# Overlapping of the expert weight loads and of the scatter-index preparation in the routed FFN phase

A Trainium2 kernel in raw Bass, reviewed for correctness before it was run.

## The reference

~~~python
import numpy as np
import jax
import jax.numpy as jnp
def _softmax(x, axis=-1):
    return jax.nn.softmax(x, axis=axis)
def _gelu(x):
    return jax.nn.gelu(x, approximate=True)
def _silu(x):
    return jax.nn.silu(x)
def _sigmoid(x):
    return jax.nn.sigmoid(x)
def _layernorm(x, axis=-1, eps=1e-05):
    m = jnp.mean(x, axis=axis, keepdims=True)
    v = jnp.var(x, axis=axis, keepdims=True)
    return (x - m) / jnp.sqrt(v + eps)
def _scatter_add(tgt, idx, src, axis=0):
    return tgt.at[idx].add(src)
def _segment_sum(src, seg, n):
    return jax.ops.segment_sum(src, seg, n)
kernel_name = 'mk_xattn_ffn_d1_seqx_r4_84ec20'
def setup_inputs(seed: int=0):
    np.random.seed(seed)
    _w = jnp.asarray
    def _rec_inputs():
        import jax
        import jax.numpy as jnp
        _rk = jax.random.key(seed)
        x = -0.0003929 + 0.9999 * jax.random.normal(jax.random.fold_in(_rk, 1), (32, 112, 512), jnp.float32)
        _lenS = 112 - jax.random.randint(jax.random.fold_in(_rk, 7), (32,), 0, max(1, 112 // 4) + 1, jnp.int32)
        _lenS2 = 375 - jax.random.randint(jax.random.fold_in(_rk, 8), (32,), 0, max(1, 375 // 4) + 1, jnp.int32)
        _ctx_2048P = jax.random.normal(jax.random.fold_in(_rk, 11), (32, 16, 512), jnp.float32)
        _ctx_2048c = jax.random.dirichlet(jax.random.fold_in(_rk, 511), 0.3 * jnp.ones((16,), jnp.float32), (32, 375))
        _ctx_2048t = jnp.einsum('bsk,bkd->bsd', _ctx_2048c, _ctx_2048P)
        _ctx_2048t = _ctx_2048t * jax.lax.rsqrt(jnp.mean(jnp.square(_ctx_2048t)) + 1e-12) * 0.953939
        ctx_2048 = -0.000514642 + 1.00011 * (_ctx_2048t + 0.3 * jax.random.normal(jax.random.fold_in(_rk, 611), (32, 375, 512), jnp.float32))
        _validS = jnp.arange(112)[None, :] < _lenS[:, None]
        _validS2 = jnp.arange(375)[None, :] < _lenS2[:, None]
        _causal = jnp.tril(jnp.ones((112, 112), dtype=bool))
        mask_BxSxS2_ff0 = jnp.where(jnp.ones((32, 112, 375), dtype=bool), 0.0, -1000000000.0).astype(jnp.float32)
        return (x, ctx_2048, mask_BxSxS2_ff0)
    x, ctx_2048, mask_BxSxS2_ff0 = _rec_inputs()
    def _L0_xattn_setup():
        import jax, jax.numpy as jnp
        import numpy as np
        NUM_HEADS = 16
        EPS = 1e-08
        def _dyn_quant(x):
            s = jnp.maximum(jnp.max(jnp.abs(x), axis=-1, keepdims=True) / 127.0, EPS)
            q = jnp.clip(jnp.round(x / s), -127.0, 127.0)
            return (q, s)
        def _quant_weight(w):
            s = jnp.maximum(jnp.max(jnp.abs(w), axis=1, keepdims=True) / 127.0, EPS)
            q = jnp.clip(jnp.round(w / s), -127.0, 127.0)
            return (q, s)
        def _w8a8_linear(x, w, b):
            qx, sx = _dyn_quant(x)
            qw, sw = _quant_weight(w)
            y = jnp.einsum('bnc,oc->bno', qx, qw) * (sx * sw[:, 0])
            return y + b
        key = jax.random.key(seed)
        ks = jax.random.split(key, 9)
        B, N, L, C = (2, 1024, 128, 512)
        sc = 0.02
        return {'x': jax.random.normal(ks[0], (B, N, C), jnp.float32), 'cond': jax.random.normal(ks[1], (B, L, C), jnp.float32), 'mask': jnp.zeros((B, N, L), jnp.float32), 'wq': jax.random.normal(ks[2], (C, C), jnp.float32) * sc, 'bq': jnp.zeros((C,), jnp.float32), 'wk': jax.random.normal(ks[3], (C, C), jnp.float32) * sc, 'bk': jnp.zeros((C,), jnp.float32), 'wv': jax.random.normal(ks[4], (C, C), jnp.float32) * sc, 'bv': jnp.zeros((C,), jnp.float32), 'wo': jax.random.normal(ks[5], (C, C), jnp.float32) * sc, 'bo': jnp.zeros((C,), jnp.float32)}
    _L0_xattn_all = _L0_xattn_setup()
    _L0_xattn_in = {k: v for k, v in _L0_xattn_all.items() if k in ('wq', 'bq', 'wk', 'bk', 'wv', 'bv', 'wo', 'bo')}
    del _L0_xattn_all
    def _L0_ffn_setup():
        import jax, jax.numpy as jnp
        import numpy as np
        from jax import lax
        TOP_K = 2
        NORM_TOPK = True
        W_SCALE = 0.02
        key = jax.random.key(seed)
        k1, k2, k3, k4 = jax.random.split(key, 4)
        B, S, D = (4, 512, 512)
        E, H = (8, 352)
        x = jax.random.normal(k1, (B, S, D), dtype=jnp.float32)
        gate_up_proj = jax.random.normal(k2, (E, 2 * H, D), dtype=jnp.float32) * W_SCALE
        down_proj = jax.random.normal(k3, (E, D, H), dtype=jnp.float32) * W_SCALE
        router_w = jax.random.normal(k4, (E, D), dtype=jnp.float32) * W_SCALE
        return {'x': x, 'gate_up_proj': gate_up_proj, 'down_proj': down_proj, 'router_w': router_w}
    _L0_ffn_all = _L0_ffn_setup()
    _L0_ffn_in = {k: v for k, v in _L0_ffn_all.items() if k in ('gate_up_proj', 'down_proj', 'router_w')}
    del _L0_ffn_all
    return {'x': x, 'ctx_2048': ctx_2048, 'mask_BxSxS2_ff0': mask_BxSxS2_ff0, 'L0_xattn_wq': _L0_xattn_in['wq'], 'L0_xattn_bq': _L0_xattn_in['bq'], 'L0_xattn_wk': _L0_xattn_in['wk'], 'L0_xattn_bk': _L0_xattn_in['bk'], 'L0_xattn_wv': _L0_xattn_in['wv'], 'L0_xattn_bv': _L0_xattn_in['bv'], 'L0_xattn_wo': _L0_xattn_in['wo'], 'L0_xattn_bo': _L0_xattn_in['bo'], 'L0_ffn_gate_up_proj': _L0_ffn_in['gate_up_proj'], 'L0_ffn_down_proj': _L0_ffn_in['down_proj'], 'L0_ffn_router_w': _L0_ffn_in['router_w']}
def reference(x, ctx_2048, mask_BxSxS2_ff0, L0_xattn_wq, L0_xattn_bq, L0_xattn_wk, L0_xattn_bk, L0_xattn_wv, L0_xattn_bv, L0_xattn_wo, L0_xattn_bo, L0_ffn_gate_up_proj, L0_ffn_down_proj, L0_ffn_router_w):
    import jax
    import jax.numpy as jnp
    def _L0_xattn_ref(x, cond, mask, wq, bq, wk, bk, wv, bv, wo, bo):
        import jax, jax.numpy as jnp
        import numpy as np
        NUM_HEADS = 16
        EPS = 1e-08
        def _dyn_quant(x):
            s = jnp.maximum(jnp.max(jnp.abs(x), axis=-1, keepdims=True) / 127.0, EPS)
            q = jnp.clip(jnp.round(x / s), -127.0, 127.0)
            return (q, s)
        def _quant_weight(w):
            s = jnp.maximum(jnp.max(jnp.abs(w), axis=1, keepdims=True) / 127.0, EPS)
            q = jnp.clip(jnp.round(w / s), -127.0, 127.0)
            return (q, s)
        def _w8a8_linear(x, w, b):
            qx, sx = _dyn_quant(x)
            qw, sw = _quant_weight(w)
            y = jnp.einsum('bnc,oc->bno', qx, qw) * (sx * sw[:, 0])
            return y + b
        B, N, C = x.shape
        L = cond.shape[1]
        H = NUM_HEADS
        D = C // H
        inv_sqrt_d = np.float32(1.0 / np.sqrt(D))
        q = _w8a8_linear(x, wq, bq).reshape(B, N, H, D).transpose(0, 2, 1, 3)
        k = (cond @ wk.T + bk).reshape(B, L, H, D).transpose(0, 2, 1, 3)
        v = (cond @ wv.T + bv).reshape(B, L, H, D).transpose(0, 2, 1, 3)
        scores = jnp.einsum('bhnd,bhld->bhnl', q, k) * inv_sqrt_d + mask[:, None]
        attn = jax.nn.softmax(scores, axis=-1)
        o = jnp.einsum('bhnl,bhld->bhnd', attn, v)
        o = o.transpose(0, 2, 1, 3).reshape(B, N, C)
        return _w8a8_linear(o, wo, bo)
    def _L0_ffn_ref(x, gate_up_proj, down_proj, router_w):
        import jax, jax.numpy as jnp
        import numpy as np
        from jax import lax
        TOP_K = 2
        NORM_TOPK = True
        W_SCALE = 0.02
        B, S, D = x.shape
        E = gate_up_proj.shape[0]
        h = x.reshape(-1, D)
        T = h.shape[0]
        logits = h @ router_w.T
        probs = jax.nn.softmax(logits.astype(jnp.float32), axis=-1)
        vals, idx = lax.top_k(probs, TOP_K)
        if NORM_TOPK:
            vals = vals / vals.sum(axis=-1, keepdims=True)
        combine = jnp.zeros((T, E), dtype=probs.dtype)
        combine = combine.at[jnp.arange(T)[:, None], idx].add(vals)
        def step(acc, per_expert):
            gup, dp, cw = per_expert
            gate, up = jnp.split(h @ gup.T, 2, axis=-1)
            y = jax.nn.silu(gate) * up @ dp.T
            return (acc + cw[:, None].astype(acc.dtype) * y, None)
        out, _ = lax.scan(step, jnp.zeros_like(h), (gate_up_proj, down_proj, combine.T))
        return out.reshape(B, S, D)
    x = x + _L0_xattn_ref(_layernorm(x, axis=-1), ctx_2048, mask_BxSxS2_ff0, L0_xattn_wq, L0_xattn_bq, L0_xattn_wk, L0_xattn_bk, L0_xattn_wv, L0_xattn_bv, L0_xattn_wo, L0_xattn_bo)
    x = x + _L0_ffn_ref(_layernorm(x, axis=-1), L0_ffn_gate_up_proj, L0_ffn_down_proj, L0_ffn_router_w)
    return x
_drawn_inputs = setup_inputs
def setup_inputs(seed=0):
    import zlib
    import numpy as np
    out = dict(_drawn_inputs(seed))
    spreads = {'L0_xattn_bq': (0.0, 0.8),
     'L0_xattn_bk': (0.0, 0.8),
     'L0_xattn_bv': (0.0, 0.1),
     'L0_xattn_bo': (0.0, 0.1)}
    factors = {'L0_xattn_wq': 7.261, 'L0_xattn_wk': 7.168}
    for name, (base, spread) in spreads.items():
        noise = np.random.default_rng([zlib.crc32(name.encode()), seed]).standard_normal(out[name].shape)
        drawn = base * np.exp(spread * noise) if base else spread * noise
        out[name] = jnp.asarray(drawn.astype(out[name].dtype))
    for name, factor in factors.items():
        out[name] = (out[name] * factor).astype(out[name].dtype)
    return out
~~~

## The kernel before

This version passed the check below.

Parts that the change does not touch are left out, as marked.

~~~python
import concourse.bass as bass
from concourse import mybir
from contextlib import ExitStack
F32 = mybir.dt.float32
F32R = mybir.dt.float32r
BF16 = mybir.dt.bfloat16
I32 = mybir.dt.int32
ALU = mybir.AluOpType
ACT = mybir.ActivationFunctionType
AX = mybir.AxisListType
H = 16
QMAX = 127.0
QEPS = 1e-8
LN_EPS = 1e-5
ROUND = 12582912.0
BIG = 3.0e38
QUARTER = 32
def attention(nc, W, x, ctx_t, mask, wq, wk_t, wv_t, wo, bq, bk, bv, bo, router_t, x1, h2):
    B, N, C = x.shape
    L = ctx_t.shape[2]
    LP = L + L % 2
    KT = C // 128
    G4 = H // 4
    LT = 3
    LC = L // LT
    assert L == LT * LC and LC <= 128 and N <= 112 and C == 512
    UNITS = KT + LT
    GH = 8
    DS, RING_T = 4, 2 * GH
    KDMAS, QDMAS = 12, 12
    with ExitStack() as ctx:
        sb = lambda name, shape, dt=F32: ctx.enter_context(nc.sbuf_tensor(name, shape, dt))
        sem = lambda name: ctx.enter_context(nc.semaphore(name))
        bank = lambda name: ctx.enter_context(nc.psum_tensor(name, [128, 512], F32))
# ... lines 35 to 74 left out
        WG, WD = W["gate_up_flat"].shape[1] // B, W["down_flat"].shape[1] // B
# ... lines 76 to 112 left out
        LOOP_OFFSET = 0
# ... lines 114 to 714 left out
                    if h == 15 and has_m and not late:
                        need(pe, o_out, 3 * m + 2)
                        for t in range(KT):
                            mm = pe.matmul(misc[0:N, :], o_int_t[:, t, :], W["wo_int"][:, t, :], start=(t == 0), stop=(t == KT - 1))
                        mm.then_inc(o_made, 1)
                    if h == 2 and has_m:
                        values(m, par + 1, 1)
                    if h == (11 if last else 10) and has_a:
                        values(it, par, 0)
            iterations(pe, body)
E = 8
SLOTS = 128
PAD_ROWS = SLOTS
def most_tiles(tokens):
    return (2 * tokens + E * (SLOTS - 1) + E - 2) // SLOTS
def route(nc, W, R, weights_by_token, pad_rows):
    N, B = W["tokens"], W["batches"]
    T, NT = N * B, R["tiles"]
    NTP = NT + NT % 2
    lg = W["logits"]
    with ExitStack() as ctx:
        sb = lambda name, shape, dt=F32: ctx.enter_context(nc.sbuf_tensor(name, shape, dt))
        sem = lambda name: ctx.enter_context(nc.semaphore(name))
        rank_ps = ctx.enter_context(nc.psum_tensor("rank_ps", [128, 512], F32))
        cols_ps = ctx.enter_context(nc.psum_tensor("cols_ps", [128, 512], F32))
        slot_ps = ctx.enter_context(nc.psum_tensor("slot_ps", [128, 512], F32))
        F16 = mybir.dt.float16
        prio = sb("prio", [128, E])
        iota = sb("iota", [128, 128])
        pad_row = sb("pad_row", [128, 1])
        at_or_after, ones16 = sb("from_here", [128, 128], BF16), sb("ones16", [128, 128], BF16)
        CONSTS = 10
        ones = sb("ones", [128, B])
        top = [sb(f"top{i}", [N, B]) for i in range(2)]
        one = [sb(f"one{i}", [N, B, E]) for i in range(2)]
        rest, work = sb("rest", [N, B, E]), sb("work", [N, B, E])
        best = sb("best", [N, B])
        gap, grown, sum2 = sb("gap", [N, B]), sb("grown", [N, B]), sb("sum2", [N, B])
        share = [sb(f"share{i}", [N, B]) for i in range(2)]
        cw, second, minus_one = sb("cw", [N, B, E]), sb("second_share", [N, B, E]), sb("minus_one", [N, B])
        cw_steps, scanned = sem("cw_steps"), sem("scanned")
        taken = sb("taken", [N, B, E], BF16)
        until = sb("until", [128, B, E])
        cnt_i, tiles, last, first = sb("cnt_i", [128, E], I32), sb("tiles", [128, E]), sb("last", [128, E]), sb("first", [128, E])
        slot = sb("slot", [N, B, E])
        at = sb("at", [N, 2, B])
        at_i, hi_i = sb("at_i", [N, 2, B], I32), sb("hi_i", [N, 2, B], I32)
        hi16, lo16, token16 = sb("hi16", [N, 2, B], F16), sb("lo16", [N, 2, B], F16), sb("token16", [N, B], F16)
        number16 = sb("number16", [128, SLOTS, B], F16)
        at_row = sb("at_row", [N, 2, SLOTS, B], F16)
        at_tile = sb("at_tile", [N, 2, NTP, B], F16)
        past = sb("past", [128, NTP, E])
        expert, place, pair = sb("expert", [128, NTP]), sb("place", [128, NTP]), sb("pair", [128, NTP])
        place_i = sb("place_i", [128, NTP], I32)
        upper, empty = sb("upper", [128, NTP]), sb("empty", [128, NTP])
        assert B % 2 == 0 and T // 2 == N * (B // 2) and T // 2 <= 2048 and SLOTS <= 2048 and NTP <= SLOTS
        consts, steps = sem("route_consts"), sem("route_steps")
        grown_done, ranked, placed, stored = sem("grown_done"), sem("ranked"), sem("placed"), sem("weights_stored")
        taken_done, zeroed, pad_written = sem("taken_done"), sem("zeroed"), sem("pad_rows_written")
        tile_made, numbered, row_made = sem("at_tile_made"), sem("at_tile_numbered"), sem("at_row_made")
        numbers_made = sem("numbers_made")
        zero = sb("zero", [128, pad_rows.shape[1]])
        block = ctx.enter_context(nc.Block())
        @block.gpsimd
        def _(pool):
            pool.iota(prio[:, :], [[-1, E]], base=E, channel_multiplier=0, allow_small_or_imprecise_dtypes=True).then_inc(consts, 1)
            pool.iota(iota[:, :], [[1, 128]], base=0, channel_multiplier=0, allow_small_or_imprecise_dtypes=True).then_inc(consts, 1)
            pool.iota(token16[:, 0:B // 2], [[N, B // 2]], base=-(T // 2), channel_multiplier=1, allow_small_or_imprecise_dtypes=True).then_inc(consts, 1)
            pool.iota(token16[:, B // 2:B], [[N, B // 2]], base=1, channel_multiplier=1, allow_small_or_imprecise_dtypes=True).then_inc(consts, 1)
            pool.iota(pad_row[:, :], [[1, 1]], base=T - T // 2, channel_multiplier=1, allow_small_or_imprecise_dtypes=True).then_inc(consts, 1)
            pool.memset(ones16[:, :], 1.0).then_inc(consts, 1)
            pool.memset(at_or_after[:, :], -1.0).then_inc(consts, 1)
            pool.memset(ones[:, :], 1.0).then_inc(consts, 1)
            pool.memset(minus_one[:, :], -1.0).then_inc(consts, 1)
            pool.wait_ge(consts, 9)
            pool.affine_select(out=at_or_after[:, :], in_=at_or_after[:, :], compare_op=ALU.is_ge, fill=0.0, base=0,
                               pattern=[[-1, 128]], channel_multiplier=1).then_inc(consts, 1)
            pool.iota(number16[:, :, :], [[1, SLOTS], [0, B]], base=0, channel_multiplier=0,
                      allow_small_or_imprecise_dtypes=True).then_inc(numbers_made, 1)
            pool.memset(zero[:, :], 0.0).then_inc(zeroed, 1)
            over_e = lambda a: a.unsqueeze(2).to_broadcast([N, B, E])
            pool.wait_ge(grown_done, 1)
            pool.tensor_scalar(sum2[:, :], grown[:, :], 1.0, 1.0, ALU.mult, ALU.add).then_inc(cw_steps, 1)
            pool.wait_ge(cw_steps, 1)
            pool.tensor_tensor(share[0][:, :], sum2[:, :], minus_one[:, :], ALU.pow).then_inc(cw_steps, 1)
            pool.wait_ge(cw_steps, 2)
            pool.tensor_tensor(share[1][:, :], grown[:, :], share[0][:, :], ALU.mult).then_inc(cw_steps, 1)
            pool.tensor_tensor(cw[:, :, :], one[0][:, :, :], over_e(share[0][:, :]), ALU.mult).then_inc(cw_steps, 1)
            pool.wait_ge(cw_steps, 3)
            pool.tensor_tensor(second[:, :, :], one[1][:, :, :], over_e(share[1][:, :]), ALU.mult).then_inc(cw_steps, 1)
            pool.wait_ge(cw_steps, 5)
            pool.tensor_tensor(cw[:, :, :], cw[:, :, :], second[:, :, :], ALU.add).then_inc(cw_steps, 1)
        @block.scalar
        def _(act):
            act.wait_ge(steps, R["gap_step"])
            act.activation(grown[:, :], gap[:, :], ACT.Exp).then_inc(grown_done, 1)
        @block.sync
        def _(sp):
            load_expert(sp, R, 0)
            sp.wait_ge(zeroed, 1)
            sp.dma_start(pad_rows, zero[:, :]).then_inc(pad_written, 16)
            sp.wait_ge(pad_written, 16)
            sp.wait_ge(cw_steps, 6)
            sp.dma_start(weights_by_token.rearrange("(b n) e -> n b e", n=N), cw[:, :, :]).then_inc(stored, 16)
            load_expert(sp, R, 1)
            sp.wait_ge(stored, 16)
        @block.tensor
        def _(pe):
            pe.wait_ge(taken_done, 1)
            pe.wait_ge(consts, CONSTS)
            flat = taken[:, :, :].rearrange("p b e -> p (b e)")
            pe.matmul(rank_ps[0:N, 0:B * E], at_or_after[0:N, 0:N], flat, start=True, stop=True).then_inc(ranked, 1)
            pe.matmul(cols_ps[:, 0:B * E], ones16[0:N, :], flat, start=True, stop=True).then_inc(ranked, 1)
            for i in range(2):
                pe.wait_ge(numbered, i + 1)
                for b in range(B):
                    if b == 0:
                        pe.wait_ge(row_made, i + 1)
                    mm = pe.matmul(slot_ps[:, 0:NTP], at_row[:, i, :, b], at_tile[:, i, :, b],
                                   start=(i == 0 and b == 0), stop=(i == 1 and b == B - 1))
            mm.then_inc(placed, 1)
        @block.vector
        def _(dve):
            count = [0]
            def link(ins):
                count[0] += 1
                ins.then_inc(steps, 1)
                dve.wait_ge(steps, count[0])
            over_b = lambda a: a.unsqueeze(1).to_broadcast([N, B, E])
            over_e = lambda a: a.unsqueeze(2).to_broadcast([N, B, E])
            left = lg[0:N, :, :]
            for i in range(2):
                link(dve.tensor_reduce(top[i][:, :], left, AX.X, ALU.max))
                link(dve.tensor_tensor(work[:, :, :], left, over_e(top[i][:, :]), ALU.is_equal))
                dve.wait_ge(consts, 1 if i == 0 else CONSTS)
                link(dve.tensor_tensor(work[:, :, :], work[:, :, :], over_b(prio[0:N, :]), ALU.mult))
                link(dve.tensor_reduce(best[:, :], work[:, :, :], AX.X, ALU.max))
                link(dve.tensor_tensor(one[i][:, :, :], over_b(prio[0:N, :]), over_e(best[:, :]), ALU.is_equal))
                if i == 0:
                    link(dve.scalar_tensor_tensor(rest[:, :, :], one[0][:, :, :], -BIG, left, ALU.mult, ALU.add))
                    left = rest[:, :, :]
            dve.tensor_tensor(taken[:, :, :], one[0][:, :, :], one[1][:, :, :], ALU.add).then_inc(taken_done, 1)
            link(dve.tensor_tensor(gap[:, :], top[1][:, :], top[0][:, :], ALU.subtract))
            assert count[0] == R["gap_step"]
            dve.wait_ge(ranked, 2)
            cols = cols_ps[:, 0:B * E].rearrange("p (b e) -> p b e", e=E)
            for e in range(E):
                dve.tensor_tensor_scan(until[:, :, e], ones[:, :], cols[:, :, e], 0.0, ALU.mult, ALU.add).then_inc(scanned, 1)
            dve.wait_ge(scanned, E)
            link(dve.tensor_scalar(cnt_i[:, :], until[:, B - 1, :], float(SLOTS - 1), float(SLOTS), ALU.add, ALU.max))
            link(dve.tensor_scalar(cnt_i[:, :], cnt_i[:, :], 7, None, ALU.arith_shift_right))
            link(dve.tensor_copy(tiles[:, :], cnt_i[:, :]))
            link(dve.tensor_tensor_scan(last[:, :], ones[:, 0:E] if B >= E else prio[:, :], tiles[:, :], 0.0, ALU.mult, ALU.add))
            link(dve.tensor_tensor(first[:, :], last[:, :], tiles[:, :], ALU.subtract))
            link(dve.tensor_scalar(first[:, :], first[:, :], float(SLOTS), None, ALU.mult))
            link(dve.tensor_tensor(slot[:, :, :], until[0:N, :, :], over_b(first[0:N, :]), ALU.add))
            link(dve.tensor_tensor(slot[:, :, :], slot[:, :, :],
                                   rank_ps[0:N, 0:B * E].rearrange("p (b e) -> p b e", e=E), ALU.add))
            for i in range(2):
                link(dve.tensor_tensor(work[:, :, :], one[i][:, :, :], slot[:, :, :], ALU.mult))
                link(dve.tensor_reduce(at[:, i, :], work[:, :, :], AX.X, ALU.add))
            link(dve.tensor_copy(at_i[:, :, :], at[:, :, :]))
            link(dve.tensor_scalar(hi_i[:, :, :], at_i[:, :, :], 7, None, ALU.arith_shift_right))
            link(dve.tensor_copy(hi16[:, :, :], hi_i[:, :, :]))
            link(dve.scalar_tensor_tensor(lo16[:, :, :], hi16[:, :, :], -float(SLOTS), at[:, :, :], ALU.mult, ALU.add))
            dve.wait_ge(numbers_made, 1)
            for i in range(2):
                dve.tensor_tensor(at_tile[:, i, :, :], number16[0:N, 0:NTP, :],
                                  hi16[:, i, :].unsqueeze(1).to_broadcast([N, NTP, B]), ALU.is_equal).then_inc(tile_made, 1)
                dve.tensor_tensor(at_row[:, i, :, :], number16[0:N, :, :],
                                  lo16[:, i, :].unsqueeze(1).to_broadcast([N, SLOTS, B]), ALU.is_equal).then_inc(row_made, 1)
                dve.wait_ge(tile_made, i + 1)
                dve.tensor_tensor(at_tile[:, i, :, :], at_tile[:, i, :, :],
                                  token16[:, :].unsqueeze(1).to_broadcast([N, NTP, B]), ALU.mult).then_inc(numbered, 1)
            link(dve.tensor_tensor(past[:, :, :], iota[:, 0:NTP].unsqueeze(2).to_broadcast([128, NTP, E]),
                                   last[:, :].unsqueeze(1).to_broadcast([128, NTP, E]), ALU.is_ge))
            link(dve.tensor_reduce(expert[:, :], past[:, :, :], AX.X, ALU.add))
            link(dve.tensor_scalar(expert[:, :], expert[:, :], float(E - 1), None, ALU.min))
            link(dve.tensor_copy(R["expert"][:, :], expert[:, :]))
            link(dve.tensor_scalar(place_i[:, :], R["expert"][:, :], 1, None, ALU.bitwise_and))
            link(dve.tensor_copy(place[:, :], place_i[:, :]))
            link(dve.scalar_tensor_tensor(pair[:, 1:NTP - 1], expert[:, 1:NTP - 1], float(E), expert[:, 2:NTP], ALU.mult, ALU.add))
            link(dve.scalar_tensor_tensor(R["pair"][:, 1:NTP - 1], place[:, 0:NTP - 2], float(E * E), pair[:, 1:NTP - 1], ALU.mult, ALU.add))
            link(dve.tensor_copy(R["last"][:, :], last[:, :]))
            dve.wait_ge(placed, 1)
            link(dve.tensor_scalar(upper[:, :], slot_ps[:, 0:NTP], 0.0, None, ALU.is_gt))
            link(dve.scalar_tensor_tensor(R["gather"][:, :], slot_ps[:, 0:NTP], float(T // 2), upper[:, :], ALU.add, ALU.subtract))
            link(dve.tensor_scalar(empty[:, :], slot_ps[:, 0:NTP], 0.0, None, ALU.is_equal))
            link(dve.scalar_tensor_tensor(R["scatter"][:, :], empty[:, :], pad_row[:, 0:1], R["gather"][:, :], ALU.mult, ALU.add))
EXPERT_DMAS = 8
def load_expert(sp, R, e):
    C, F2 = R["gate_up_dram_hi"].shape[1:]
    F = F2 // 2
    full, KT = F // 128, C // 128
    FT = -(-F // 128)
    issued = 0
    for part in ("hi", "lo"):
        gate_up = R[f"gate_up_{part}"][:, e % 2 * KT * F2:(e % 2 + 1) * KT * F2].bitcast(F32).rearrange("p (t f) -> p t f", t=KT)
        down = R[f"down_{part}"][:, e % 2 * FT * C:(e % 2 + 1) * FT * C].bitcast(F32).rearrange("p (t c) -> p t c", t=FT)
        gate_up_src = R[f"gate_up_dram_{part}"][e, :, :].rearrange("(t p) f -> p t f", p=128)
        down_src = R[f"down_dram_{part}"][e, :, :]
        for pieces in (((gate_up[:, 0:KT // 2, :], gate_up_src[:, 0:KT // 2, :]),),
                       ((gate_up[:, KT // 2:KT, :], gate_up_src[:, KT // 2:KT, :]),),
                       ((down[:, 0:full, :], down_src[0:128 * full, :].rearrange("(t p) c -> p t c", p=128)),
                        (down[0:F - 128 * full, full, :], down_src[128 * full:F, :]))):
            if issued and e >= 2:
                sp.wait_ge(R["loaded"][e], 16 * issued)
            for dst, src in pieces:
                sp.dma_start(dst, src).then_inc(R["loaded"][e], 16)
                issued += 1
def experts(nc, W, R, h2, weights_by_token, out):
    NT = R["tiles"]
    C, F2 = R["gate_up_dram_hi"].shape[1:]
    F = F2 // 2
    KT, FT = C // 128, -(-F // 128)
    FP = FT * 128
    FK = [min(128, F - 128 * k) for k in range(FT)]
    with ExitStack() as ctx:
        sb = lambda name, shape, dt=F32: ctx.enter_context(nc.sbuf_tensor(name, shape, dt))
        sem = lambda name: ctx.enter_context(nc.semaphore(name))
        bank = lambda name: ctx.enter_context(nc.psum_tensor(name, [128, 512], F32))
        h_ps, a_ps = bank("h_ps"), bank("a_ps")
        gate_ps, up_ps, y_ps = [[bank(f"{n}_ps{i}") for i in range(2)] for n in ("gate", "up", "y")]
        rows, cw = sb("rows", [128, 2, C]), sb("cw_rows", [128, 2, E])
        gi, si = [sb(f"gather_idx{i}", [128, 1], I32) for i in range(2)], [sb(f"scatter_idx{i}", [128, 1], I32) for i in range(2)]
        share = sb("row_share", [128, 2])
        h_hi, h_lo = sb("h_hi", [128, 2, C], F32R), sb("h_lo", [128, 2, C], F32R)
        silu, a = sb("silu", [128, 2, F]), sb("a", [128, 2, FP])
        a_hi, a_lo = sb("a_hi", [128, FP], F32R), sb("a_lo", [128, FP], F32R)
        y = sb("y_rows", [128, 2, C])
        padded, place_free = sem("padded"), sem("place_free")
        gi_set, si_set, go = sem("gi_set"), sem("si_set"), sem("go")
        rows_in, cw_in, scattered = [sem("rows_in0"), sem("rows_in1")], [sem("cw_in0"), sem("cw_in1")], sem("scattered")
        h_turned, h_hi_made, h_lo_made, gated, silu_made, act_made = sem("h_turned"), sem("h_hi_made"), sem("h_lo_made"), sem("gated"), sem("silu_made"), sem("act_made")
        a_turned, a_hi_made, a_lo_made, down_made, share_made, y_made = sem("a_turned"), sem("a_hi_made"), sem("a_lo_made"), sem("down_made"), sem("share_made"), sem("y_made")
        def need(eng, s, count):
            if not isinstance(count, int) or count > 0:
                eng.wait_ge(s, count)
        def iterations(eng, body):
            lo, hi = 4, NT - 2 - NT % 2
            for t in range(-2, min(lo, NT + 2)):
                body(t, t // 2, t % 2)
            with eng.Fori(lo // 2, hi // 2) as j:
                for k in range(2):
                    body(j * 2 + k, j, k, True)
            for t in range(hi, NT + 2):
                body(t, t // 2, t % 2)
        def exists(t, inside):
            return inside or 0 <= t < NT
        def column(table, t, inside):
            return table[:, bass.ds(t, 1)] if inside else table[:, t:t + 1]
        def expert_of(eng, t, inside):
            return eng.value_load(R["expert"][0:1, bass.ds(t, 1)] if inside else R["expert"][0:1, t:t + 1], min_val=0, max_val=E - 1)
        block = ctx.enter_context(nc.Block())
        @block.sync
        def _(sp):
            for e in range(E):
                if e >= 2:
                    sp.wait_ge(down_made, sp.value_load(R["last"][0:1, e - 2:e - 1], min_val=0, max_val=NT) + 1)
                    sp.sem_inc(place_free, 1)
                    load_expert(sp, R, e)
                sp.wait_ge(R["loaded"][e], 16 * EXPERT_DMAS)
                sp.sem_inc(R["weights_ready"], 1)
        @block.gpsimd
        def _(pool):
            def body(t, half, par, inside=False):
                if exists(t + 2, inside):
                    need(pool, rows_in[par], 16 * (half + 1))
                    need(pool, cw_in[par], 16 * (half + 1))
                    pool.tensor_copy(gi[par][:, :], column(R["gather"], t + 2, inside)).then_inc(gi_set, 1)
                    need(pool, gi_set, t + 3)
                    need(pool, h_turned, t + 1)
                    pool.sem_inc(go, 1)
                    pool.indirect_dma_start(rows[:, par, :], None, h2, bass.IndirectOffsetOnAxis(ap=gi[par][:, 0:1], axis=0)).then_inc(rows_in[par], 16)
                if exists(t - 2, inside):
                    need(pool, scattered, 16 * (t - 2))
                    pool.tensor_copy(si[par][:, :], column(R["scatter"], t - 2, inside)).then_inc(si_set, 1)
                    need(pool, si_set, t - 1)
                    need(pool, y_made, t - 1)
                    pool.sem_inc(go, 1)
                    pool.indirect_dma_start(out, bass.IndirectOffsetOnAxis(ap=si[par][:, 0:1], axis=0), y[:, par, :], None,
                                            compute_op=ALU.add).then_inc(scattered, 16)
                if exists(t + 2, inside):
                    need(pool, share_made, t + 1)
                    pool.sem_inc(go, 1)
                    pool.indirect_dma_start(cw[:, par, :], None, weights_by_token, bass.IndirectOffsetOnAxis(ap=gi[par][:, 0:1], axis=0)).then_inc(cw_in[par], 16)
            iterations(pool, body)
            pool.wait_ge(scattered, 16 * NT)
        @block.scalar
        def _(act):
            def body(t, half, par, inside=False):
                other = 1 - par
                if exists(t - 1, inside):
                    need(act, a_turned, t)
                    need(act, down_made, t)
                    act.activation(a_hi[:, :], a_ps[:, 0:FP], ACT.Identity).then_inc(a_hi_made, 1)
                if exists(t + 1, inside):
                    need(act, h_turned, t + 2)
                    need(act, gated, t)
                    act.activation(h_hi[:, other, :], h_ps[:, 0:C], ACT.Identity).then_inc(h_hi_made, 1)
                if exists(t, inside):
                    need(act, gated, t + 1)
                    need(act, act_made, t - 1)
                    act.activation(silu[:, par, :], gate_ps[par][:, 0:F], ACT.Silu).then_inc(silu_made, 1)
                if exists(t - 1, inside):
                    need(act, down_made, t + 1)
                    need(act, share_made, t)
                    need(act, scattered, 16 * (t - 2))
                    act.activation(y[:, other, :], y_ps[other][:, 0:C], ACT.Copy, scale=share[:, other:other + 1]).then_inc(y_made, 1)
            iterations(act, body)
        @block.vector
        def _(dve):
            dve.memset(a[:, :, F:FP], 0.0).then_inc(padded, 1)
            def body(t, half, par, inside=False):
                other = 1 - par
                if exists(t - 1, inside):
                    need(dve, a_hi_made, t)
                    dve.tensor_tensor(a_lo[:, :], a_ps[:, 0:FP], a_hi[:, :].bitcast(F32), ALU.subtract).then_inc(a_lo_made, 1)
                if exists(t + 1, inside):
                    need(dve, h_hi_made, t + 2)
                    dve.tensor_tensor(h_lo[:, other, :], h_ps[:, 0:C], h_hi[:, other, :].bitcast(F32), ALU.subtract).then_inc(h_lo_made, 1)
                if exists(t, inside):
                    e = expert_of(dve, t, inside)
                    need(dve, cw_in[par], 16 * (half + 1))
                    need(dve, y_made, t - 1)
                    dve.tensor_copy(share[:, par:par + 1], cw[:, par, bass.ds(e, 1)]).then_inc(share_made, 1)
                    need(dve, silu_made, t + 1)
                    need(dve, a_turned, t - 1)
                    dve.tensor_tensor(a[:, par, 0:F], silu[:, par, :], up_ps[par][:, 0:F], ALU.mult).then_inc(act_made, 1)
            iterations(dve, body)
        @block.tensor
        def _(pe):
            pe.wait_ge(padded, 1)
            pe.sem_inc(down_made, 1)
            known = {}
            def experts_of(t, par, inside):
                if not inside:
                    return (expert_of(pe, t, False) if exists(t, False) else None,
                            expert_of(pe, t - 1, False) % 2 if exists(t - 1, False) else None)
                if par == 0:
                    pair = pe.value_load(R["pair"][0:1, bass.ds(t, 1)], min_val=0, max_val=2 * E * E - 1)
                    known["first"], known["second"] = pair // E % E, pair % E
                    return known["first"], pair // (E * E)
                return known["second"], known["first"] % 2
            def gate_and_up(t, par, place, steps):
                for k in steps:
                    for h, w in ((h_hi, "gate_up_hi"), (h_hi, "gate_up_lo"), (h_lo, "gate_up_hi")):
                        for i, ps in enumerate((gate_ps[par], up_ps[par])):
                            mm = pe.matmul(ps[:, 0:F], h[:, par, 128 * k:128 * k + 128],
                                           R[w][:, bass.ds(place * (KT * F2) + (k * F2 + i * F), F)],
                                           start=(k == 0 and h is h_hi and w == "gate_up_hi"), stop=(k == KT - 1 and h is h_lo))
                return mm
            def body(t, half, par, inside=False):
                other = 1 - par
                expert, place1 = experts_of(t, par, inside)
                if exists(t, inside):
                    place = expert % 2
                    pe.wait_ge(R["weights_ready"], expert + 1)
                    need(pe, h_lo_made, t + 1)
                    need(pe, act_made, t - 1)
                    gate_and_up(t, par, place, range(KT // 2))
                if exists(t - 1, inside):
                    need(pe, act_made, t)
                    need(pe, a_lo_made, t - 1)
                    for k in range(FT):
                        mm = pe.transpose(a_ps[:, 128 * k:128 * k + 128], a[:, other, 128 * k:128 * k + 128], W["ident"][:, :])
                    mm.then_inc(a_turned, 1)
                if exists(t + 1, inside):
                    need(pe, rows_in[other], 16 * ((par + 1) // 2 + half + 1))
                    need(pe, h_lo_made, t + 1)
                    for k in range(KT):
                        mm = pe.transpose(h_ps[:, 128 * k:128 * k + 128], rows[:, other, 128 * k:128 * k + 128], W["ident"][:, :])
                    mm.then_inc(h_turned, 1)
                if exists(t, inside):
                    gate_and_up(t, par, place, range(KT // 2, KT)).then_inc(gated, 1)
                if exists(t - 1, inside):
                    need(pe, a_lo_made, t)
                    need(pe, y_made, t - 2)
                    for k in range(FT):
                        for h, w in ((a_hi, "down_hi"), (a_hi, "down_lo"), (a_lo, "down_hi")):
                            mm = pe.matmul(y_ps[other][:, 0:C], h[0:FK[k], 128 * k:128 * k + 128],
                                           R[w][0:FK[k], bass.ds(place1 * (FT * C) + k * C, C)],
                                           start=(k == 0 and h is a_hi and w == "down_hi"), stop=(k == FT - 1 and h is a_lo))
                    mm.then_inc(down_made, 1)
            iterations(pe, body)
def program(nc, x, ctx_t, mask, wq, bq, wk_t, bk, wv_t, bv, wo, bo, gate_up_t, down_t, router_t, out):
    B, N, C = x.shape
    T = B * N
    dram = lambda name, shape: nc.dram_tensor(name, shape, F32, kind="Internal").ap()
    h2, weights_by_token = dram("h2_rows", (T, C)), dram("weights_by_token", (T, E))
    gate_up_dram = {part: dram(f"gate_up_dram_{part}", gate_up_t.shape) for part in ("hi", "lo")}
    down_dram = {part: dram(f"down_dram_{part}", down_t.shape) for part in ("hi", "lo")}
    flat = lambda a: a.rearrange("e k n -> (e k n)").rearrange("(p f) -> p f", p=128)
    with ExitStack() as ctx:
        sb = lambda name, shape, dt=F32: ctx.enter_context(nc.sbuf_tensor(name, shape, dt))
        W = {"tokens": N, "batches": B, "rows": T, "ident": sb("ident", [128, 128]), "ident16": sb("ident16", [128, 128], BF16),
             "logits": sb("logits", [128, B, E]), "gate_up_flat": flat(gate_up_t), "down_flat": flat(down_t)}
        for part in ("hi", "lo"):
            W[f"gate_up_{part}"], W[f"down_{part}"] = flat(gate_up_dram[part]), flat(down_dram[part])
        with ExitStack():
            attention(nc, W, x, ctx_t, mask, wq, wk_t, wv_t, wo, bq, bk, bv, bo, router_t, out[0:T, :].rearrange("(b n) c -> b n c", n=N),
                      h2.rearrange("(b n) c -> b n c", n=N))
        sb = lambda name, shape, dt=F32: ctx.enter_context(nc.sbuf_tensor(name, shape, dt))
        NT = most_tiles(T)
        width = NT + NT % 2
        F2, FT = gate_up_t.shape[2], -(-down_t.shape[1] // 128)
        R = {"tiles": NT, "gap_step": 12, "gather": sb("gather", [128, width], I32),
             "scatter": sb("scatter", [128, width], I32), "expert": sb("expert_of_tile", [128, width], I32),
             "pair": sb("pair_of_tiles", [128, width], I32), "last": sb("last_tile", [128, E], I32),
             "loaded": [ctx.enter_context(nc.semaphore(f"expert_loaded{e}")) for e in range(E)],
             "weights_ready": ctx.enter_context(nc.semaphore("weights_ready"))}
        for part in ("hi", "lo"):
            R[f"gate_up_dram_{part}"], R[f"down_dram_{part}"] = gate_up_dram[part], down_dram[part]
            R[f"gate_up_{part}"] = sb(f"gate_up_{part}", [128, 2 * (C // 128) * F2], F32R)
            R[f"down_{part}"] = sb(f"down_{part}", [128, 2 * FT * C], F32R)
        route(nc, W, R, weights_by_token, out[T:T + PAD_ROWS, :])
        experts(nc, W, R, h2, weights_by_token, out)
_OUT = "out"
def kernel(x, ctx_2048, mask_BxSxS2_ff0, L0_xattn_wq, L0_xattn_bq, L0_xattn_wk, L0_xattn_bk, L0_xattn_wv, L0_xattn_bv,
           L0_xattn_wo, L0_xattn_bo, L0_ffn_gate_up_proj, L0_ffn_down_proj, L0_ffn_router_w):
    import numpy as np
    import concourse.bacc as bacc
    from concourse import mybir as _mybir
    from concourse.bass_utils import run_bass_kernel_spmd as run
    turn = lambda a, *axes: np.ascontiguousarray(np.transpose(np.asarray(a), axes))
    whole = lambda a: np.ascontiguousarray(np.asarray(a))
    arrays = {
        "x": whole(x), "ctx_t": turn(ctx_2048, 0, 2, 1), "mask": whole(mask_BxSxS2_ff0),
        "wq": whole(L0_xattn_wq), "bq": whole(L0_xattn_bq), "wk_t": turn(L0_xattn_wk, 1, 0), "bk": whole(L0_xattn_bk),
        "wv_t": turn(L0_xattn_wv, 1, 0), "bv": whole(L0_xattn_bv), "wo": whole(L0_xattn_wo), "bo": whole(L0_xattn_bo),
        "gate_up_t": turn(L0_ffn_gate_up_proj, 0, 2, 1), "down_t": turn(L0_ffn_down_proj, 0, 2, 1),
        "router_t": turn(L0_ffn_router_w, 1, 0),
    }
    nc = bacc.Bacc("TRN2", target_bir_lowering=False, num_devices=1)
    aps = {n: nc.dram_tensor(n, a.shape, _mybir.dt.from_np(a.dtype), kind="ExternalInput").ap() for n, a in arrays.items()}
    B, N, C = arrays["x"].shape
    aps[_OUT] = nc.dram_tensor(_OUT, (B * N + PAD_ROWS, C), _mybir.dt.float32, kind="ExternalOutput").ap()
    program(nc, **aps)
    r = run(nc, [arrays], core_ids=[0])
    return r.results[0][_OUT][:B * N].reshape(B, N, C)
~~~

## The change

The change shortens two serial stretches of the expert phase. `load_expert` now lets the next group of weight DMAs start while the previous group is still moving: a new counter, `landed`, holds the wait one group behind what has been issued. On the Pool queue, the scatter indices of a tile are copied as soon as the buffer of the same parity is free. Only the scatter itself still waits for the scatter before it, so the index copy hides behind that DMA.

~~~diff
--- before.py
+++ after.py
@@ -906,9 +906,9 @@
     C, F2 = R["gate_up_dram_hi"].shape[1:]
     F = F2 // 2
     full, KT = F // 128, C // 128
     FT = -(-F // 128)
-    issued = 0
+    issued, landed = 0, 0
     for part in ("hi", "lo"):
         gate_up = R[f"gate_up_{part}"][:, e % 2 * KT * F2:(e % 2 + 1) * KT * F2].bitcast(F32).rearrange("p (t f) -> p t f", t=KT)
         down = R[f"down_{part}"][:, e % 2 * FT * C:(e % 2 + 1) * FT * C].bitcast(F32).rearrange("p (t c) -> p t c", t=FT)
         gate_up_src = R[f"gate_up_dram_{part}"][e, :, :].rearrange("(t p) f -> p t f", p=128)
@@ -916,10 +916,11 @@
         for pieces in (((gate_up[:, 0:KT // 2, :], gate_up_src[:, 0:KT // 2, :]),),
                        ((gate_up[:, KT // 2:KT, :], gate_up_src[:, KT // 2:KT, :]),),
                        ((down[:, 0:full, :], down_src[0:128 * full, :].rearrange("(t p) c -> p t c", p=128)),
                         (down[0:F - 128 * full, full, :], down_src[128 * full:F, :]))):
-            if issued and e >= 2:
-                sp.wait_ge(R["loaded"][e], 16 * issued)
+            if landed and e >= 2:
+                sp.wait_ge(R["loaded"][e], 16 * landed)
+            landed = issued
             for dst, src in pieces:
                 sp.dma_start(dst, src).then_inc(R["loaded"][e], 16)
                 issued += 1
 def experts(nc, W, R, h2, weights_by_token, out):
@@ -986,10 +987,11 @@
                     need(pool, h_turned, t + 1)
                     pool.sem_inc(go, 1)
                     pool.indirect_dma_start(rows[:, par, :], None, h2, bass.IndirectOffsetOnAxis(ap=gi[par][:, 0:1], axis=0)).then_inc(rows_in[par], 16)
                 if exists(t - 2, inside):
+                    need(pool, scattered, 16 * (t - 3))
+                    pool.tensor_copy(si[par][:, :], column(R["scatter"], t - 2, inside)).then_inc(si_set, 1)
                     need(pool, scattered, 16 * (t - 2))
-                    pool.tensor_copy(si[par][:, :], column(R["scatter"], t - 2, inside)).then_inc(si_set, 1)
                     need(pool, si_set, t - 1)
                     need(pool, y_made, t - 1)
                     pool.sem_inc(go, 1)
                     pool.indirect_dma_start(out, bass.IndirectOffsetOnAxis(ap=si[par][:, 0:1], axis=0), y[:, par, :], None,
~~~

## The check

The check is the build for the chip, then a run in the instruction-level simulator with its race detector on. The run must end, and the outputs must be finite and agree with the reference within bounds. The ways it can end:

A. it passes
B. a data race: two accesses to the same memory (SBUF, PSUM or DRAM) that nothing orders, a PSUM bank conflict among them
C. a semaphore race: a wait that different increments can meet, or an increment or clear that is not ordered with a wait and can change what the wait sees
D. deadlock or hang: instructions wait on each other for ever, whether the build finds the cycle, the simulator stops, or the run times out
E. NaN or inf turns up in an output or on the way
F. wrong values: finite, but they differ from the reference by more than the check allows
G. a read of memory that was never written or still holds another tile's data, or an access out of bounds
H. the build refuses the kernel: no space, an operand or instruction that the hardware rules do not allow, or a check of the builder such as low-precision accumulation
I. the chip stops the program with an error

## The review, before the run

**Pool, `si[par]`.** In body t the copy overwrites the indices that scatter t-4 read. The new guard is `need(pool, scattered, 16 * (t - 3))`, which covers scatters 0 to t-4. Pool had already met that count in body t-1, just before it issued scatter t-3, so the guard repeats a known fact. The copy therefore cannot race with a DMA still reading the indices. At t=2 and t=3 the count is not positive and `need` skips it; scatters 0 and 1 use fresh buffers. Inside the loop t starts at 4, so the first count is 16.

**`scattered`.** `need(pool, scattered, 16 * (t - 2))` still precedes the indirect DMA, so one scatter is in flight at a time. Accumulating writes to `out` stay serial. ScalarE's wait on 16*(t-2) before rewriting `y[:, other, :]` can only be met by scatters 0 to t-3, because scatter t-2 is issued after that count is reached. `si_set` still reaches t-1 before the DMA reads the indices. No wait depends on a later instruction, so no new cycle arises.

**Weight buffers.** The place is freed by `sp.wait_ge(down_made, ... + 1)` before `load_expert`, as before. The groups now in flight together write disjoint slices: two halves of `gate_up`, then `down` at tiles 0-1 and rows 0-95 of tile 2, first for hi and then for lo. Sources are DRAM that nothing writes in this phase. TensorE consumes only after `sp.wait_ge(R["loaded"][e], 16 * EXPERT_DMAS)`, that is 128 for eight DMAs, followed by `weights_ready`. Values are therefore safe. Experts 0 and 1 skip the inner waits.

**`R["loaded"][e]`, the inner waits.** For e = 2 to 7 the groups issue 1, 1, 2, 1, 1 and 2 DMAs. Before the change, every inner wait asked for all increments issued so far: 16 of 16, 32 of 32, 64 of 64, 80 of 80, 96 of 96. Only one set of increments could meet each of them.

After the change the waits are:
- before group 1: none, since `landed` is 0;
- before group 2: 16, with two DMAs (32) issued;
- before group 3: 32, with four (64) issued;
- before group 4: 64, with five (80) issued;
- before group 5: 80, with six (96) issued.

Take the first. DMAs 0 and 1 are both in flight and both add 16 to the same semaphore, and SP has waited for neither. `wait_ge(R["loaded"][e], 16)` can be met by DMA 0, by DMA 1, or by a mixture of their per-engine increments. The Trainium skill, "DMA: Bandwidth & Descriptors", says that DMAs from one issuing engine do not complete in FIFO order. It also says that two in-flight DMAs sharing a semaphore can satisfy a lower threshold before the earlier one has landed. The code adds no ordering: both DMAs are on the SP queue with nothing between them.

This wait only throttles the loads, so no operand depends on which DMA met it. A check of semaphores themselves would still object, because the threshold does not identify its increments. The rest of the phase avoids this shape: `rows_in` and `cw_in` have one semaphore per parity, and `scattered` is drained before the next scatter. These inner waits deserve the least trust. They would be accepted only if the detector treats completions on one DMA queue as ordered.

**Other.** Shapes, dtypes, PSUM use and numerics are untouched. The extra register expression `16 * (t - 3)` has the same form as its neighbour. The final count of 128 is still reached for every expert, so nothing hangs.

Chances: A 0.29, B 0.03, C 0.63, D 0.01, E 0.005, F 0.01, G 0.005, H 0.015, I 0.005.

Forecast: C

## The result

The version failed with a semaphore race.

~~~text
SemaphoreRace: SP (I-6422) waits for semaphore $168 expert_loaded2 >= 16, which can be met by SP (I-6419) (incremented it to 16) and also by SP (I-6420) (incremented it to 32): on hardware the wait may pass after either.
~~~

## The repair

A later version passed the same check. Against the failing version:

~~~diff
--- before.py
+++ after.py
@@ -901,34 +901,35 @@
             link(dve.scalar_tensor_tensor(R["gather"][:, :], slot_ps[:, 0:NTP], float(T // 2), upper[:, :], ALU.add, ALU.subtract))
             link(dve.tensor_scalar(empty[:, :], slot_ps[:, 0:NTP], 0.0, None, ALU.is_equal))
             link(dve.scalar_tensor_tensor(R["scatter"][:, :], empty[:, :], pad_row[:, 0:1], R["gather"][:, :], ALU.mult, ALU.add))
 EXPERT_DMAS = 8
 def load_expert(sp, R, e):
     C, F2 = R["gate_up_dram_hi"].shape[1:]
     F = F2 // 2
     full, KT = F // 128, C // 128
     FT = -(-F // 128)
-    issued, landed = 0, 0
+    issued, turn = [0, 0], 0
     for part in ("hi", "lo"):
         gate_up = R[f"gate_up_{part}"][:, e % 2 * KT * F2:(e % 2 + 1) * KT * F2].bitcast(F32).rearrange("p (t f) -> p t f", t=KT)
         down = R[f"down_{part}"][:, e % 2 * FT * C:(e % 2 + 1) * FT * C].bitcast(F32).rearrange("p (t c) -> p t c", t=FT)
         gate_up_src = R[f"gate_up_dram_{part}"][e, :, :].rearrange("(t p) f -> p t f", p=128)
         down_src = R[f"down_dram_{part}"][e, :, :]
         for pieces in (((gate_up[:, 0:KT // 2, :], gate_up_src[:, 0:KT // 2, :]),),
                        ((gate_up[:, KT // 2:KT, :], gate_up_src[:, KT // 2:KT, :]),),
                        ((down[:, 0:full, :], down_src[0:128 * full, :].rearrange("(t p) c -> p t c", p=128)),
                         (down[0:F - 128 * full, full, :], down_src[128 * full:F, :]))):
-            if landed and e >= 2:
-                sp.wait_ge(R["loaded"][e], 16 * landed)
-            landed = issued
+            if issued[turn] and e >= 2:
+                sp.wait_ge(R["loaded"][turn][e], 16 * issued[turn])
             for dst, src in pieces:
-                sp.dma_start(dst, src).then_inc(R["loaded"][e], 16)
-                issued += 1
+                sp.dma_start(dst, src).then_inc(R["loaded"][turn][e], 16)
+                issued[turn] += 1
+            turn = 1 - turn
+    assert issued == [EXPERT_DMAS // 2] * 2
 def experts(nc, W, R, h2, weights_by_token, out):
     NT = R["tiles"]
     C, F2 = R["gate_up_dram_hi"].shape[1:]
     F = F2 // 2
     KT, FT = C // 128, -(-F // 128)
     FP = FT * 128
     FK = [min(128, F - 128 * k) for k in range(FT)]
     with ExitStack() as ctx:
         sb = lambda name, shape, dt=F32: ctx.enter_context(nc.sbuf_tensor(name, shape, dt))
@@ -968,19 +969,20 @@
             return eng.value_load(R["expert"][0:1, bass.ds(t, 1)] if inside else R["expert"][0:1, t:t + 1], min_val=0, max_val=E - 1)
         block = ctx.enter_context(nc.Block())
         @block.sync
         def _(sp):
             for e in range(E):
                 if e >= 2:
                     sp.wait_ge(down_made, sp.value_load(R["last"][0:1, e - 2:e - 1], min_val=0, max_val=NT) + 1)
                     sp.sem_inc(place_free, 1)
                     load_expert(sp, R, e)
-                sp.wait_ge(R["loaded"][e], 16 * EXPERT_DMAS)
+                for turn in range(2):
+                    sp.wait_ge(R["loaded"][turn][e], 16 * EXPERT_DMAS // 2)
                 sp.sem_inc(R["weights_ready"], 1)
         @block.gpsimd
         def _(pool):
             def body(t, half, par, inside=False):
                 if exists(t + 2, inside):
                     need(pool, rows_in[par], 16 * (half + 1))
                     need(pool, cw_in[par], 16 * (half + 1))
                     pool.tensor_copy(gi[par][:, :], column(R["gather"], t + 2, inside)).then_inc(gi_set, 1)
                     need(pool, gi_set, t + 3)
@@ -1117,19 +1119,19 @@
             attention(nc, W, x, ctx_t, mask, wq, wk_t, wv_t, wo, bq, bk, bv, bo, router_t, out[0:T, :].rearrange("(b n) c -> b n c", n=N),
                       h2.rearrange("(b n) c -> b n c", n=N))
         sb = lambda name, shape, dt=F32: ctx.enter_context(nc.sbuf_tensor(name, shape, dt))
         NT = most_tiles(T)
         width = NT + NT % 2
         F2, FT = gate_up_t.shape[2], -(-down_t.shape[1] // 128)
         R = {"tiles": NT, "gap_step": 12, "gather": sb("gather", [128, width], I32),
              "scatter": sb("scatter", [128, width], I32), "expert": sb("expert_of_tile", [128, width], I32),
              "pair": sb("pair_of_tiles", [128, width], I32), "last": sb("last_tile", [128, E], I32),
-             "loaded": [ctx.enter_context(nc.semaphore(f"expert_loaded{e}")) for e in range(E)],
+             "loaded": [[ctx.enter_context(nc.semaphore(f"expert_loaded{e}_{turn}")) for e in range(E)] for turn in range(2)],
              "weights_ready": ctx.enter_context(nc.semaphore("weights_ready"))}
         for part in ("hi", "lo"):
             R[f"gate_up_dram_{part}"], R[f"down_dram_{part}"] = gate_up_dram[part], down_dram[part]
             R[f"gate_up_{part}"] = sb(f"gate_up_{part}", [128, 2 * (C // 128) * F2], F32R)
             R[f"down_{part}"] = sb(f"down_{part}", [128, 2 * FT * C], F32R)
         route(nc, W, R, weights_by_token, out[T:T + PAD_ROWS, :])
         experts(nc, W, R, h2, weights_by_token, out)
 _OUT = "out"
 def kernel(x, ctx_2048, mask_BxSxS2_ff0, L0_xattn_wq, L0_xattn_bq, L0_xattn_wk, L0_xattn_bk, L0_xattn_wv, L0_xattn_bv,
~~~

## Why

The fault is in `load_expert`. The counter `landed` trails `issued` by one group, so `sp.wait_ge(R["loaded"][e], 16 * landed)` asks for less than the DMAs already issued will add to the same semaphore.

For e = 2 the six groups issue 1, 1, 2, 1, 1 and 2 DMAs. Entering group 0, `landed` is 0, so there is no wait. Then `landed = issued` stores 0 and one DMA goes out. Entering group 1, `landed` is still 0, so again there is no wait. Then `landed` becomes 1 and a second DMA goes out. Entering group 2, SP waits for 16 while 32 is on its way.

SP has waited for neither DMA, and both carry `.then_inc(R["loaded"][e], 16)`. Either completion takes the semaphore to 16 or beyond.

The tool's message says exactly this. The wait on `expert_loaded2 >= 16` can be met by I-6419, which took the semaphore to 16, and also by I-6420, which took it to 32. Only the two `gate_up` halves of part "hi" have been issued to that semaphore before this wait, so those two DMAs are the pair. The message names no other wait. By the same arithmetic the later ones have the same shape: 32 with 64 issued, 64 with 80 issued, and 80 with 96 issued. Whether the tool would have reported them too is not shown.

The version before did not have this. Its wait used `16 * issued`, the sum of every increment issued so far, so the count could be met only when all of those DMAs had finished.

The repair removes the fault by giving each expert two semaphores, used in turn: `turn = 1 - turn` after each group, and `sp.wait_ge(R["loaded"][turn][e], 16 * issued[turn])`. The groups on turn 0 issue 1, 2 and 1 DMAs, and those on turn 1 issue 1, 1 and 2.

The inner waits on turn 0 are 16 with 16 issued and 48 with 48 issued. On turn 1 they are 16 with 16 issued and 32 with 32 issued. Each wait again asks for every increment issued to its semaphore, so it names one set of completions.

The group just before, on the other semaphore, may still be in flight, so the intended overlap of two groups is kept. This cures the ambiguity rather than hiding it.

The rest of that diff follows from the split. The final wait becomes one wait of 64 on each semaphore, `16 * EXPERT_DMAS // 2`. The assertion checks four DMAs per turn, and `"loaded"` becomes a pair of lists.

The Pool change, with its guard `16 * (t - 3)` and the index copy moved ahead of the wait on the previous scatter, is untouched by the repair. The repaired version passed with it in place, and the message names only SP instructions, so nothing shown ties it to the failure.

Dropping the inner waits altogether would also remove the ambiguous thresholds, at the cost of the limit on groups in flight (not run). The evidence does not settle whether that limit matters for anything but speed.

## On a chip

On a chip the wait could pass while the first group is still moving, since the skill's DMA page says completions are not FIFO per issuing engine and that two DMAs sharing a semaphore can fill a lower count early. By the code this would only let more loads overlap: the groups write disjoint slices and TensorE reads only after the full count of 128, so wrong values are not expected. No run shown was on a chip.

## The review in hindsight

The forecast was right and the review named the cause. The deciding step was to list each inner wait against the increments already issued, above all "before group 2: 16, with two DMAs (32) issued". The review then refused to infer order from both DMAs being on the SP queue. The tool reported that very wait, with the semaphore at 16 after one DMA and at 32 after the other.

The review also kept two questions apart: whether data could go wrong, which by the code the disjoint slices and the final wait of 128 speak against, and whether a threshold identifies its increments. Its doubt that the detector might treat one DMA queue as ordered is now answered by the message. The review cleared the Pool change, and the repair left that change in place and passed.

## What to carry to other kernels

When a wait is relaxed to trail the DMAs issued, compare its threshold with the sum of all increments already issued to that semaphore. If the sum is larger and the DMAs are not ordered by an earlier wait, the threshold does not say which of them finished, even when they share one queue. One way to keep two groups in flight, which passed here, is to alternate two semaphores so that each wait asks for everything issued to its own; check that the consumer still waits for the full count of both. A wait that only throttles is held to the same rule by the check.
